# Moving the attention-mask ("barred") computation from the scalar engine to the vector engine, with a shorter edge count on the tensor engine and a new tile and bank schedule

A Trainium2 kernel in raw Bass, reviewed for correctness before it was run.

## The reference

~~~python
import numpy as np
import jax
import jax.numpy as jnp
def _softmax(x, axis=-1):
    return jax.nn.softmax(x, axis=axis)
def _gelu(x):
    return jax.nn.gelu(x, approximate=True)
def _silu(x):
    return jax.nn.silu(x)
def _sigmoid(x):
    return jax.nn.sigmoid(x)
def _layernorm(x, axis=-1, eps=1e-05):
    m = jnp.mean(x, axis=axis, keepdims=True)
    v = jnp.var(x, axis=axis, keepdims=True)
    return (x - m) / jnp.sqrt(v + eps)
def _scatter_add(tgt, idx, src, axis=0):
    return tgt.at[idx].add(src)
def _segment_sum(src, seg, n):
    return jax.ops.segment_sum(src, seg, n)
kernel_name = 'mk_adj_preln_d2_adj_r2_ecfc8c'
def setup_inputs(seed: int=0):
    np.random.seed(seed)
    _w = jnp.asarray
    def _rec_inputs():
        import jax
        import jax.numpy as jnp
        _gk = jax.random.key(seed)
        x = -0.0005146 + 1 * jax.random.normal(jax.random.fold_in(_gk, 1), (8, 1024, 128), jnp.float32)
        _a = jax.random.bernoulli(jax.random.fold_in(_gk, 2), 0.0078125, (8, 1024, 1024))
        adj = _a.astype(jnp.int32)
        return (x, adj)
    x, adj = _rec_inputs()
    def _L0_gnn_setup():
        import jax, jax.numpy as jnp
        import numpy as np
        B, N, C, OUT, S = (4, 1024, 128, 128, 25)
        DENSITY = 0.008
        key = jax.random.key(seed)
        kA, kX, kW = jax.random.split(key, 3)
        A = jax.random.bernoulli(kA, DENSITY, (B, N, N)).astype(jnp.int32)
        X = jax.random.normal(kX, (B, N, C), dtype=jnp.float32)
        W = jax.random.normal(kW, (2 * C, OUT), dtype=jnp.float32) * np.float32(1.0 / np.sqrt(2 * C))
        b = jnp.zeros((OUT,), dtype=jnp.float32)
        return {'A': A, 'X': X, 'W': W, 'b': b}
    _L0_gnn_all = _L0_gnn_setup()
    _L0_gnn_in = {k: v for k, v in _L0_gnn_all.items() if k in ('W', 'b')}
    del _L0_gnn_all
    def _L1_gnn_setup():
        import jax, jax.numpy as jnp
        import numpy as np
        DIM = 128
        HEADS = 8
        HEAD_DIM = DIM // HEADS
        DFF = 4 * DIM
        EPS = 1e-05
        def _layernorm(x, g, b):
            m = jnp.mean(x, axis=-1, keepdims=True)
            v = jnp.mean(jnp.square(x - m), axis=-1, keepdims=True)
            return (x - m) * jax.lax.rsqrt(v + EPS) * g + b
        key = jax.random.key(seed)
        ks = jax.random.split(key, 12)
        B, N = (8, 512)
        s = 1.0 / np.sqrt(DIM)
        x = jax.random.normal(ks[0], (B, N, DIM), dtype=jnp.float32)
        adj = jax.random.randint(ks[1], (B, N, N), 0, 2, dtype=jnp.int32)
        return {'x': x, 'adj': adj, 'Wqkv': jax.random.normal(ks[2], (3 * DIM, DIM), jnp.float32) * s, 'bqkv': jnp.zeros((3 * DIM,), jnp.float32), 'Wo': jax.random.normal(ks[3], (DIM, DIM), jnp.float32) * s, 'bo': jnp.zeros((DIM,), jnp.float32), 'ln1_g': jnp.ones((DIM,), jnp.float32), 'ln1_b': jnp.zeros((DIM,), jnp.float32), 'W1': jax.random.normal(ks[4], (DFF, DIM), jnp.float32) * s, 'b1': jnp.zeros((DFF,), jnp.float32), 'W2': jax.random.normal(ks[5], (DIM, DFF), jnp.float32) * (1.0 / np.sqrt(DFF)), 'b2': jnp.zeros((DIM,), jnp.float32), 'ln2_g': jnp.ones((DIM,), jnp.float32), 'ln2_b': jnp.zeros((DIM,), jnp.float32)}
    _L1_gnn_all = _L1_gnn_setup()
    _L1_gnn_in = {k: v for k, v in _L1_gnn_all.items() if k in ('Wqkv', 'bqkv', 'Wo', 'bo', 'ln1_g', 'ln1_b', 'W1', 'b1', 'W2', 'b2', 'ln2_g', 'ln2_b')}
    del _L1_gnn_all
    return {'x': x, 'adj': adj, 'L0_gnn_W': _L0_gnn_in['W'], 'L0_gnn_b': _L0_gnn_in['b'], 'L1_gnn_Wqkv': _L1_gnn_in['Wqkv'], 'L1_gnn_bqkv': _L1_gnn_in['bqkv'], 'L1_gnn_Wo': _L1_gnn_in['Wo'], 'L1_gnn_bo': _L1_gnn_in['bo'], 'L1_gnn_ln1_g': _L1_gnn_in['ln1_g'], 'L1_gnn_ln1_b': _L1_gnn_in['ln1_b'], 'L1_gnn_W1': _L1_gnn_in['W1'], 'L1_gnn_b1': _L1_gnn_in['b1'], 'L1_gnn_W2': _L1_gnn_in['W2'], 'L1_gnn_b2': _L1_gnn_in['b2'], 'L1_gnn_ln2_g': _L1_gnn_in['ln2_g'], 'L1_gnn_ln2_b': _L1_gnn_in['ln2_b']}
def reference(x, adj, L0_gnn_W, L0_gnn_b, L1_gnn_Wqkv, L1_gnn_bqkv, L1_gnn_Wo, L1_gnn_bo, L1_gnn_ln1_g, L1_gnn_ln1_b, L1_gnn_W1, L1_gnn_b1, L1_gnn_W2, L1_gnn_b2, L1_gnn_ln2_g, L1_gnn_ln2_b):
    import jax
    import jax.numpy as jnp
    def _L0_gnn_ref(A, X, W, b):
        import jax, jax.numpy as jnp
        import numpy as np
        B, N, C, OUT, S = (4, 1024, 128, 128, 25)
        DENSITY = 0.008
        mask = A != 0
        neg_inf = jnp.float32(-jnp.inf)
        pri = -jnp.arange(N, dtype=jnp.float32)
        scores = jnp.where(mask, pri, neg_inf)
        vals, idx = jax.lax.top_k(scores, S)
        valid = vals > neg_inf
        feats = jax.vmap(lambda x, i: x[i])(X, idx)
        feats = jnp.where(valid[..., None], feats, neg_inf)
        agg = feats.max(axis=2)
        degree = mask.sum(axis=-1)
        agg = jnp.where((degree <= S)[..., None], jnp.maximum(agg, 0.0), agg)
        h = jnp.concatenate([X, agg], axis=-1)
        out = jax.nn.relu(jnp.einsum('bnf,fo->bno', h, W) + b)
        return out
    def _L1_gnn_ref(x, adj, Wqkv, bqkv, Wo, bo, ln1_g, ln1_b, W1, b1, W2, b2, ln2_g, ln2_b):
        import jax, jax.numpy as jnp
        import numpy as np
        DIM = 128
        HEADS = 8
        HEAD_DIM = DIM // HEADS
        DFF = 4 * DIM
        EPS = 1e-05
        def _layernorm(x, g, b):
            m = jnp.mean(x, axis=-1, keepdims=True)
            v = jnp.mean(jnp.square(x - m), axis=-1, keepdims=True)
            return (x - m) * jax.lax.rsqrt(v + EPS) * g + b
        B, N, _ = x.shape
        eye = jnp.eye(N, dtype=bool)[None]
        allowed = (adj > 0) | (jnp.swapaxes(adj, 1, 2) > 0) | eye
        qkv = x @ Wqkv.T + bqkv
        q, k, v = jnp.split(qkv, 3, axis=-1)
        def heads(t):
            return t.reshape(B, N, HEADS, HEAD_DIM).transpose(0, 2, 1, 3)
        q, k, v = (heads(q), heads(k), heads(v))
        scale = 1.0 / np.sqrt(HEAD_DIM)
        scores = jnp.einsum('bhqd,bhkd->bhqk', q * scale, k)
        scores = jnp.where(allowed[:, None], scores, -jnp.inf)
        attn = jax.nn.softmax(scores, axis=-1)
        ctx = jnp.einsum('bhqk,bhkd->bhqd', attn, v)
        ctx = ctx.transpose(0, 2, 1, 3).reshape(B, N, DIM)
        attn_out = ctx @ Wo.T + bo
        x = _layernorm(x + attn_out, ln1_g, ln1_b)
        ff = jax.nn.relu(x @ W1.T + b1) @ W2.T + b2
        x = _layernorm(x + ff, ln2_g, ln2_b)
        return x
    h = jnp.maximum(_layernorm(x, axis=-1), 0.0)
    x = x + _L0_gnn_ref(adj, h, L0_gnn_W, L0_gnn_b)
    h = jnp.maximum(_layernorm(x, axis=-1), 0.0)
    x = x + _L1_gnn_ref(h, adj, L1_gnn_Wqkv, L1_gnn_bqkv, L1_gnn_Wo, L1_gnn_bo, L1_gnn_ln1_g, L1_gnn_ln1_b, L1_gnn_W1, L1_gnn_b1, L1_gnn_W2, L1_gnn_b2, L1_gnn_ln2_g, L1_gnn_ln2_b)
    return x
_drawn_inputs = setup_inputs
def setup_inputs(seed=0):
    import zlib
    import numpy as np
    out = dict(_drawn_inputs(seed))
    spreads = {'L0_gnn_b': (0.0, 0.1),
     'L1_gnn_bqkv': (0.0, 0.1),
     'L1_gnn_bo': (0.0, 0.1),
     'L1_gnn_ln1_g': (1.0, 0.2),
     'L1_gnn_ln1_b': (0.0, 0.1),
     'L1_gnn_b1': (0.0, 0.298),
     'L1_gnn_b2': (0.0, 0.1),
     'L1_gnn_ln2_g': (1.0, 0.2),
     'L1_gnn_ln2_b': (0.0, 0.1)}
    factors = {}
    for name, (base, spread) in spreads.items():
        noise = np.random.default_rng([zlib.crc32(name.encode()), seed]).standard_normal(out[name].shape)
        drawn = base * np.exp(spread * noise) if base else spread * noise
        out[name] = jnp.asarray(drawn.astype(out[name].dtype))
    for name, factor in factors.items():
        out[name] = (out[name] * factor).astype(out[name].dtype)
    return out
~~~

## The kernel before

This version passed the check below.

Parts that the change does not touch are left out, as marked.

~~~python
import concourse.bass as bass
from concourse import mybir
from contextlib import ExitStack
fp32 = mybir.dt.float32
bf16 = mybir.dt.bfloat16
fp16 = mybir.dt.float16
i32 = mybir.dt.int32
ALU = mybir.AluOpType
ACT = mybir.ActivationFunctionType
AX = mybir.AxisListType
B, N, C = 8, 1024, 128
P = 128
T = N // P
HALF = N // 2
TH = T // 2
S = 25
LW = 32
DEST, COUNT = 25, 26
HEADS, D = 8, 16
DFF = 4 * C
FC = DFF // P
EPS = 1e-5
SCALE = 1.0 / D ** 0.5
MASKED = -float(2 ** 100)
GROUP = 4
SPAN = P // GROUP
VW = D + 1
UNITS = 4
STEPS = UNITS * T
SAFE = 60.0 / SCALE
CHUNKS = 8
CW = N // CHUNKS
MAGIC = float(0x5F3759DF)
NA = 13
BASE = [16, 11, 10, 9, 8, 7, 6, 5]
CUTS = [[18, 20, S], [12, S], [11, S], [10, S], [9, S], [8, S], [7, S], [6, S]]
L0B, BO, B12, BV = range(4)
G2, B2R = range(2)
PROJECTIONS = [(0, 0, 0), (1, 0, 0), (1, 0, 1), (0, 1, 0), (1, 1, 0), (1, 1, 1), (0, 0, 1), (0, 1, 1)]
FAR_AT = {0: [(0, 0), (1, 1)], 1: [(2, 0)], 2: [(3, 1), (4, 0)], 4: [(5, 1)], 5: [(6, 2)], 6: [(7, 2)]}
NEAR_AT = {17: [(0, 2), (1, 0)], 20: [(2, 2)], 21: [(3, 2)], 23: [(4, 2)], 24: [(5, 2), (6, 0)], 25: [(7, 2)]}
HID_AT = {9: [(0, 0), (1, 1)], 10: [(2, 0), (3, 1)], 13: [(4, 1), (5, 2)], 14: [(6, 1), (7, 2)]}
FFN_AT = {11: (0, 0), 12: (0, 1), 15: (1, 0), 16: (1, 1)}
PROJ_AT = {26: [(0, 0), (1, 1)], 27: [(2, 0), (3, 1)], 28: [(4, 2), (5, 0)], 29: [(6, 1), (7, 2)]}
MASK_AT = {7: 0, 9: 1, 11: 2, 13: 3, 15: 4, 17: 5, 19: 6, 21: 7}
AGGS = 4
class Chain:
    def __init__(self, eng, sem):
        self.eng, self.sem, self.n = eng, sem, 0
    def step(self, ins):
        ins.then_inc(self.sem, 1)
        self.n += 1
    def settle(self):
        self.eng.wait_ge(self.sem, self.n)
    def link(self, ins):
        self.step(ins)
        self.settle()
def program(nc, x, adj, L0_W, L0_b, Wqkv, bqkv, Wo, bo, ln1_g, ln1_b, W1, b1, W2, b2, ln2_g, ln2_b, out):
    h_rows = nc.dram_tensor("h_rows", [B * (N + 1), C], fp32).ap()
    lists = [nc.dram_tensor("neighbour_lists%d" % k, [N, LW], i32).ap() for k in range(2)]
    pooled = [nc.dram_tensor("pooled_rows%d" % k, [N, C], fp32).ap() for k in range(2)]
    ctx = ExitStack()
    with ctx:
        def sb(name, shape, dt=fp32):
            return ctx.enter_context(nc.sbuf_tensor(name, shape, dt))
        def sem(name):
            return ctx.enter_context(nc.semaphore(name))
        identf = sb("identf", [P, P])
        identb = sb("identb", [P, P], bf16)
        negident = sb("negident", [P, P], bf16)
        before = sb("before", [P, P], bf16)
# ... lines 72 to 126 left out
        y2 = h2T[:, :].rearrange("p (t c) -> p t c", t=T)
        q_near = sb("q_near", [P, 2, HALF])
        q_far = sb("q_far", [P, 2, 2, HALF])
        k_g0 = sb("k_g0", [P, N])
        k_g1 = sb("k_g1", [P, 2, N])
# ... lines 132 to 152 left out
        sc = ctx.enter_context(nc.psum_tensor("sc", [P, 4, HALF], fp32))
        cb = ctx.enter_context(nc.psum_tensor("cb", [P, HALF], fp32))
        m = ctx.enter_context(nc.psum_tensor("m", [P, 3, HALF], fp32))
# ... lines 156 to 235 left out
        ADJ = [s_adj_in0, s_adj_in1]
        VA = [s_va_in0, s_va_in1]
        VA_LOADS = 16 * (2 * GROUP - 1)
        W_LOADS = 16 * (1 + 3 + 1 + FC + 1 + 2 + 5 + 2 * 2 * GROUP + FC + 2)
# ... lines 240 to 265 left out
        with nc.Block() as block:
            @block.sync
            def _(sp):
# ... lines 269 to 308 left out
                def turn_values(f, hg):
                    sp.wait_ge(s_v_sb, 2 * f + 2)
                    if f:
                        sp.wait_ge(s_pv, STEPS * f - (0 if hg else T))
                    for a in range(GROUP):
                        at = a * SPAN
# ... lines 315 to 466 left out
            def _(dve):
                ch = Chain(dve, s_chain)
                def moments(src, st, mv, tiles=(0, T)):
                    for t in range(*tiles):
                        ch.step(nc.vector.bn_stats(st[:, t, :], src(t)))
# ... lines 472 to 474 left out
                    ch.settle()
                def inverse_roots(mv, w, tiles=(0, T)):
                    k = slice(*tiles)
                    mv, w = mv[:, k, :], w[:, :, k]
# ... lines 479 to 512 left out
                def list_tile(l, t):
                    dve.wait_ge(ADJ[t % 2], 16 * (TH * l + t // 2 + 1))
                    nc.vector.scalar_tensor_tensor(out=keys[:, t, :], in0=adj_t[:, t % 2, :], scalar=0.0, in1=prio[:, :],
                                                   op0=ALU.not_equal, op1=ALU.mult).then_inc(s_adj_used, 1)
                    dve.wait_ge(s_adj_used, l * T + t + 1)
                    for c in range(CHUNKS):
                        ch.step(nc.vector.max(cand[:, t, 8 * c:8 * c + 8], keys[:, t, c * CW:(c + 1) * CW]))
                def merge_pair(t0):
                    pair = (t0, t0 + 1)
                    done = dict.fromkeys(pair, ch.n)
                    for k in range(4):
                        for t in pair:
                            dve.wait_ge(s_chain, done[t])
                            src = left[:, t % 2, :] if k else cand[:, t, :]
                            ch.step(nc.vector.max(vals[:, t, 8 * k:8 * k + 8], src))
                            done[t] = ch.n
                        if k < 3:
                            for t in pair:
                                dve.wait_ge(s_chain, done[t])
                                src = left[:, t % 2, :] if k else cand[:, t, :]
                                ch.step(nc.vector.match_replace(out=left[:, t % 2, :], in_to_replace=vals[:, t, 8 * k:8 * k + 8], in_values=src, imm_value=0.0))
# ... lines 534 to 556 left out
                def make_lists(r):
                    ch.link(nc.vector.tensor_scalar(rprod[:, :, 0:S], vals[:, :, 0:S], 0.0, None, ALU.is_gt))
                    ch.link(nc.vector.tensor_reduce(cnt[:, :], rprod[:, :, 0:S], AX.X, ALU.add))
                    levels = level[:, :].rearrange("p (a v) -> p a v", a=1).to_broadcast([P, T, COUNT])
                    counts = cnt[:, :].rearrange("p (t a) -> p t a", a=1).to_broadcast([P, T, COUNT])
                    ch.step(nc.vector.tensor_tensor(above[:, :, :], counts, levels, ALU.is_gt))
                    ch.link(nc.vector.tensor_tensor(onehot[:, :, :], counts, levels, ALU.is_equal))
                    ch.link(nc.vector.tensor_reduce(rprod[:, 0, :], above[:, :, :].rearrange("p t v -> p v t"), AX.X, ALU.add))
                    nc.vector.tensor_copy(abovesum[:, :], rprod[:, 0, :]).then_inc(s_rank_in, 1)
                    if r:
                        dve.wait_ge(s_lists_out, 16 * T * r)
                    ch.step(nc.vector.tensor_scalar(lst[:, :, 0:S], vals[:, :, 0:S], -1.0, float(N + r * (N + 1)), ALU.mult, ALU.add))
                    ch.step(nc.vector.tensor_copy(lst[:, :, DEST:DEST + 1], node_i[:, :].rearrange("p (t a) -> p t a", a=1)))
                    nc.vector.tensor_copy(lst[:, :, COUNT:COUNT + 1], cnt[:, :].rearrange("p (t a) -> p t a", a=1)).then_inc(s_ranks, 1)
                def list_ranks(r):
                    dve.wait_ge(s_rank_counts, r + 1)
                    dve.wait_ge(s_ranks, 2 * r + 1)
                    ch.settle()
                    ch.link(nc.vector.tensor_tensor(rprod[:, :, :], m[:, 2, 0:T * COUNT].rearrange("p (t v) -> p t v", t=T), onehot[:, :, :], ALU.mult))
                    ch.link(nc.vector.tensor_reduce(cnt[:, :], rprod[:, :, :], AX.X, ALU.add))
                    nc.vector.tensor_copy(rank_i[:, :], cnt[:, :]).then_inc(s_ranks, 1)
# ... lines 578 to 614 left out
                    with dve.Else():
                        dve.sem_inc(s_chain, ch.n - at)
                    ch.settle()
                    dve.sem_inc(s_pooled, 1)
                def context(g, u):
                    qh, hg = divmod(u, 2)
                    dve.wait_ge(s_ctx_rows, UNITS * g + u + 1)
                    c = m[:, 2, :].rearrange("p (t g d) -> p t g d", t=TH, g=GROUP)
                    ch.link(nc.vector.reciprocal(rden[:, :, :], c[:, :, :, D]))
                    rd = rden[:, :, :].rearrange("p t (g a) -> p t g a", a=1).to_broadcast([P, TH, GROUP, D])
                    o = ctxn[:, qh * TH:(qh + 1) * TH, hg * GROUP * D:(hg + 1) * GROUP * D].rearrange("p t (g d) -> p t g d", d=D)
                    nc.vector.tensor_tensor(o, c[:, :, :, 0:D], rd, ALU.mult).then_inc(s_ctxn, 1)
                def residual(p):
                    for h in range(2):
                        dve.wait_ge(s_proj_ready, 2 * p + h + 1)
                        k = slice(h * TH, (h + 1) * TH)
                        nc.vector.scalar_tensor_tensor(out=y[:, k, :], in0=h2[:, p % 2, k, :], scalar=0.0,
                                                       in1=m[:, h, :].rearrange("p (t c) -> p t c", t=TH), op0=ALU.max, op1=ALU.add).then_inc(s_y_ready, 1)
                    dve.wait_ge(s_y_ready, 2 * p + 2)
                    moments(lambda t: y[:, t, :], st3, mv3)
                    ch.link(inverse_roots(mv3, nw3))
                    for t in range(T):
                        nc.vector.tensor_scalar(y[:, t, :], y[:, t, :], nw3[:, 4, t:t + 1], nw3[:, 3, t:t + 1], ALU.mult, ALU.add).then_inc(s_n_ready, 1)
                def finish(p, h):
                    tiles = (h * TH, (h + 1) * TH)
                    k = slice(*tiles)
                    def ffn(t):
                        return m[:, h, t % TH * C:(t % TH + 1) * C]
                    dve.wait_ge(s_ffn_ready, 2 * p + h + 1)
                    moments(ffn, st4, mv4, tiles)
                    ch.link(inverse_roots(mv4, nw4, tiles))
                    dve.wait_ge(s_qk_ready, 8 * min(p + 2, B))
                    if p:
                        dve.wait_ge(s_out_stored, 32 * p)
                    for t in range(*tiles):
                        nc.vector.tensor_scalar(y2[:, t, :], ffn(t), nw4[:, 4, t:t + 1], nw4[:, 3, t:t + 1], ALU.mult, ALU.add).then_inc(s_ffn_used, 1)
                    dve.wait_ge(s_ffn_used, T * p + (h + 1) * TH)
                    ch.link(nc.vector.tensor_tensor(y2[:, k, :], y2[:, k, :], rows[:, G2:G2 + 1, :].to_broadcast([P, TH, C]), ALU.mult))
                    dve.wait_ge(s_x1b, p + 1)
                    nc.vector.tensor_tensor(y2[:, k, :], y2[:, k, :], x1[:, p % 2, k, :], ALU.add).then_inc(s_out_ready, 1)
                def linear(f):
# ... lines 656 to 664 left out
                    for h in range(2):
                        for t in range(h * TH, (h + 1) * TH):
                            last = nc.vector.tensor_scalar(h2[:, f % 2, t, :], x1[:, f % 2, t, :], nw2[:, 4, t:t + 1], nw2[:, 3, t:t + 1], ALU.mult, ALU.add)
                        last.then_inc(s_h2_ready, 1)
                def largest(f):
                    def amax_of(j, a, g, v):
                        ch.step(nc.vector.tensor_reduce(amax[:, a, g, j:j + 1], v, AX.X, ALU.max, apply_absolute_value=True))
                    dve.wait_ge(s_qk_sb, 8 * f + 3)
                    amax_of(0, 0, 0, q_near[:, 0, :])
                    amax_of(0, 1, 0, k_g0[:, 0:HALF])
                    amax_of(1, 1, 0, k_g0[:, HALF:N])
                    dve.wait_ge(s_qk_sb, 8 * f + 6)
                    amax_of(0, 0, 1, q_near[:, 1, :])
                    amax_of(0, 1, 1, k_g1[:, f % 2, 0:HALF])
                    amax_of(1, 1, 1, k_g1[:, f % 2, HALF:N])
                def largest_rest(f):
                    def amax_of(j, a, g, v):
                        ch.step(nc.vector.tensor_reduce(amax[:, a, g, j:j + 1], v, AX.X, ALU.max, apply_absolute_value=True))
                    dve.wait_ge(s_qk_sb, 8 * f + 8)
                    amax_of(1, 0, 0, q_far[:, f % 2, 0, :])
                    amax_of(1, 0, 1, q_far[:, f % 2, 1, :])
                    ch.settle()
                    ch.link(nc.vector.tensor_reduce(pmax[:, :, :], amax[:, :, :, :], AX.X, ALU.max))
                    nc.vector.tensor_tensor(prod[:, :], pmax[:, 0, :], pmax[:, 1, :], ALU.mult).then_inc(s_prod_ready, 1)
                    dve.wait_ge(s_flag_row, f + 1)
                    ch.link(nc.vector.tensor_reduce(nflag[0:1, :], m[0:1, 2, 0:HEADS], AX.X, ALU.max))
                    nc.vector.tensor_scalar(nflag_i[0:1, f % 2:f % 2 + 1], nflag[0:1, :], SAFE, None, ALU.is_gt).then_inc(s_nflag, 1)
                def wide_maxima(g, qh):
# ... lines 693 to 696 left out
                    with dve.If(wide > 0):
# ... lines 698 to 701 left out
                        dve.wait_ge(s_gmax, at + count)
                        nc.vector.tensor_scalar(shift[:, :], shift[:, :], -1.0, None, ALU.mult).then_inc(s_gshift, 1)
                        dve.wait_ge(s_gshift_row, 2 * g + qh + 1)
                        nc.vector.tensor_copy(shf[:, :], sc[0:count, 0, 0:P]).then_inc(s_gshift, 1)
                    with dve.Else():
                        dve.sem_inc(s_gmax, count)
                        dve.sem_inc(s_gshift, 2)
                setup()
                for s in range(-3, B + 1):
                    g, p, f, r, l = s, s - 1, s + 1, s + 2, s + 3
                    if live(g):
                        wide_maxima(g, 0)
                    if live(f):
                        pool_tile(f, 3)
                    if live(p):
                        context(p, 3)
                    if live(r):
                        find_crowded()
                        crowded_tiles(r)
                        make_lists(r)
                    if live(f):
                        pool_tile(f, 4)
                    if live(p):
                        residual(p)
                    if live(f):
                        pool_tile(f, 5)
                    if live(r):
                        list_ranks(r)
                    if s == -2:
                        bias_tiles()
                    if live(l):
                        list_tile(l, 0)
                    if live(f):
                        pool_tile(f, 6)
                    if live(g):
                        context(g, 0)
                    if live(l):
                        dve.wait_ge(s_x_in, 16 * (l + 1))
                        moments(lambda t: xh[:, t, :], st1, mv1)
                        inverse_roots(mv1, nw1).then_inc(s_rstd1, 1)
                        list_tile(l, 1)
                        merge_pair(0)
                    late = live(f) and not live(g)
                    if live(l) and not late:
                        list_tile(l, 2)
                        list_tile(l, 3)
                        merge_pair(2)
                    if live(f):
                        pool_tile(f, 7)
                    if live(p):
                        finish(p, 0)
                    if live(g):
                        wide_maxima(g, 1)
                    if live(p):
                        finish(p, 1)
                    if live(g):
                        context(g, 1)
                    if live(f):
                        linear(f)
                    if live(r):
                        pool_tile(r, 0)
                    if live(l) and not late:
                        list_tile(l, 4)
                    if live(r):
                        pool_tile(r, 1)
                    if live(g):
                        context(g, 2)
                    if live(l) and not late:
                        list_tile(l, 5)
                        merge_pair(4)
                    if live(f):
                        largest(f)
                    if live(l) and not late:
                        list_tile(l, 6)
                    if live(r):
                        pool_tile(r, 2)
                    if live(f):
                        largest_rest(f)
                    if live(l) and late:
                        for t in range(2, T - 2, 2):
                            list_tile(l, t)
                            list_tile(l, t + 1)
                            merge_pair(t)
                        list_tile(l, 6)
                    if live(l):
                        list_tile(l, 7)
                        merge_pair(6)
            @block.scalar
            def _(act):
                def setup():
                    act.wait_ge(s_setup, 3)
                    for a in range(2):
                        act.wait_ge(s_wT_ready, 1)
                        nc.scalar.activation(wqk[:, a, :, :].rearrange("p g (h w) -> p (g h) w", h=GROUP)[:, :, 0:D],
                                             sc[:, 0, a * C:(a + 1) * C].rearrange("p (h d) -> p h d", d=D), ACT.Copy)
                    nc.scalar.activation(wv[:, :], sc[:, 0, 2 * C:3 * C], ACT.Copy)
                    nc.scalar.activation(woT[:, :], sc[:, 0, 3 * C:4 * C], ACT.Copy).then_inc(s_wT_sb, 1)
                    act.wait_ge(s_wT_ready, 2)
                    nc.scalar.activation(stage_w1, sc[:, 1, :], ACT.Copy)
                    nc.scalar.activation(w1T[:, :], sc[:, 1, :], ACT.Copy, scale=g1c[:, 0:1]).then_inc(s_wT_sb, 1)
                    act.wait_ge(s_wT_ready, 3)
                    nc.scalar.activation(w2T[:, :, :], sc[:, 2, :].rearrange("p (c o) -> p c o", c=FC), ACT.Copy).then_inc(s_wT_sb, 1)
                def half_out(dst, bank, ready, n, done, func=ACT.Copy):
                    act.wait_ge(ready, n)
                    nc.scalar.activation(dst, m[:, bank, :], func).then_inc(done, 1)
                def halves_out(dst, g, ready, done, func=ACT.Copy):
                    for h in range(2):
                        half_out(dst[:, h * HALF:(h + 1) * HALF], h, ready, 2 * g + h + 1, done, func)
                def bar(g, kt, bank, half, counts, done):
                    act.wait_ge(counts, T * g + kt + 1)
                    nc.scalar.activation(barred[:, kt, half * HALF:(half + 1) * HALF], m[:, bank, :], ACT.Relu, bias=1.0, scale=-1.0).then_inc(done, 1)
                def exps(g, n):
                    i = STEPS * g + n
                    for pair in range(2):
                        act.wait_ge(s_scores, 2 * i + pair + 1)
                        if i >= 2 and pair == 0:
                            act.wait_ge(s_pv, i - 1)
                        nc.scalar.activation(probs[:, i % 2, 2 * pair:2 * pair + 2, :], sc[:, 2 * pair:2 * pair + 2, :], ACT.Exp, scale=SCALE).then_inc(s_probs, 1)
                def context_out(g, u):
                    act.wait_ge(s_pv, STEPS * g + T * (u + 1))
                    if UNITS * g + u:
                        act.wait_ge(s_ctx_rows, UNITS * g + u)
                    nc.scalar.activation(ctx_raw[:, :], cb[:, :], ACT.Copy).then_inc(s_ctx_sb, 1)
                def load_mask_tile(i):
                    f, t = divmod(i, T)
                    act.dma_start(adj_m[:, :], adj[f, t * P:(t + 1) * P, :]).then_inc(s_mask_in, 16)
                def mask_tile(f, t):
                    i = T * f + t
                    act.wait_ge(s_mask_in, 16 * (i + 1))
                    nc.scalar.activation(m1[:, t, :], adj_m[:, :], ACT.Relu).then_inc(s_m1_ready, 1)
                    if i + 1 < B * T:
                        act.wait_ge(s_m1_ready, i + 1)
                        load_mask_tile(i + 1)
                def first_norm(l, t):
                    if t == 0:
                        act.wait_ge(s_rstd1, l + 1)
                    nc.scalar.activation(xh[:, t, :], xh[:, t, :], ACT.Relu, bias=nw1[:, 3, t:t + 1], scale=nw1[:, 4, t:t + 1]).then_inc(s_h_ready, 1)
                def hidden(p, c, bank):
                    half, k = divmod(c, FC)
                    act.wait_ge(s_hid_ready, 2 * FC * p + c + 1)
                    if half and k == 0:
                        act.wait_ge(s_ffn_ready, 2 * p + 1)
                    nc.scalar.activation(hid[:, k, :], m[:, bank, :], ACT.Relu, bias=b1c[:, k:k + 1]).then_inc(s_hid_sb, 1)
                def projection(f, j, bank):
                    a, hg, _h = PROJECTIONS[j]
                    act.wait_ge(s_qk_ready, 8 * f + j + 1)
                    nc.scalar.activation(projected(j, f), m[:, bank, :], ACT.Identity, bias=bqk[:, a, hg:hg + 1]).then_inc(s_qk_sb, 1)
                def value_rows(f, h):
                    act.wait_ge(s_v_ready, 2 * f + h + 1)
                    if f and h == 0:
                        act.wait_ge(s_va_in0, VA_LOADS * f)
                        act.wait_ge(s_va_in1, VA_LOADS * f)
                    nc.scalar.activation(v_rows[:, :, h * TH:(h + 1) * TH, 0:D].rearrange("p g t d -> p t g d"),
                                         m[:, h, :].rearrange("p (t g d) -> p t g d", t=TH, d=D), ACT.Copy).then_inc(s_v_sb, 1)
                setup()
                act.wait_ge(s_setup_dve, 2)
                load_mask_tile(0)
                for s in range(-3, B + 1):
                    g, p, f, r, l = s, s - 1, s + 1, s + 2, s + 3
                    for n in range(STEPS):
                        if live(g):
                            exps(g, n)
                        if n == 0 and live(p):
                            context_out(p, 3)
                        if n in (8, 16, 24) and live(g):
                            context_out(g, n // T - 1)
                        if live(g):
                            for kt, bank in FAR_AT.get(n, ()):
                                bar(g, kt, bank, 1, s_far_counts, s_far_ready)
                        if n == 3 and live(p):
                            halves_out(turned, p, s_ctxT_ready, s_ctxT_sb)
                        if n == 8 and live(p):
                            halves_out(turned, p, s_nT_ready, s_nT_sb)
                        if live(p):
                            for c, bank in HID_AT.get(n, ()):
                                hidden(p, c, bank)
                        if live(f) and n in MASK_AT:
                            mask_tile(f, MASK_AT[n])
                        if live(l) and n in (22, 23):
                            for t in range((n - 22) * TH, (n - 21) * TH):
                                first_norm(l, t)
                        if live(f):
                            if n in (18, 19):
                                h = n - 18
                                half_out(hT[:, h * HALF:(h + 1) * HALF], 0, s_hT_ready, 2 * f + h + 1, s_hT_sb)
                            for kt, bank in NEAR_AT.get(n, ()):
                                bar(f, kt, bank, 0, s_near_counts, s_near_ready)
                            if n == 20:
                                halves_out(aT, f, s_aT_ready, s_aT_sb)
                            if n == 25:
                                if p >= 0:
                                    act.wait_ge(s_out_stored, 32 * (p + 1))
                                halves_out(h2T, f, s_h2T_ready, s_h2T_sb, ACT.Relu)
                            if n == 30:
                                value_rows(f, 0)
                                value_rows(f, 1)
                            for j, bank in PROJ_AT.get(n, ()):
                                projection(f, j, bank)
            @block.tensor
            def _(pe):
                freed = [None, None, None]
# ... lines 903 to 905 left out
                def bias_rows(bank, j):
                    nc.tensor.matmul(m[:, bank, :], onesb[:, :], bias_t[:, j:j + 1, :].to_broadcast([P, TH, C]), start=True, stop=False)
                def transposes(bank, src, done):
                    refill(bank)
                    for t in range(TH):
                        last = nc.tensor.transpose(m[:, bank, t * C:(t + 1) * C], src[:, t, :], identf[:, :])
                    last.then_inc(done, 1)
                def setup():
                    pe.wait_ge(s_w_in, W_LOADS)
                    pe.wait_ge(s_setup, 3)
                    for g in range(3):
                        for j in range(4):
                            k = 4 * g + j
                            last = nc.tensor.transpose(sc[:, g, j * C:(j + 1) * C], wstage[:, k * C:(k + 1) * C], identf[:, :])
                        last.then_inc(s_wT_ready, 1)
                    pe.wait_ge(s_wT_sb, 3)
                    for c in range(FC):
                        last = nc.tensor.matmul(m[:, 0, c:c + 1], stage_w1[:, c * P:(c + 1) * P], g1c[:, 1:2], start=True, stop=True)
                    last.then_inc(s_b1_ready, 1)
                    freed[0] = (s_bias_ready, 1)
                def count_edges(f, kt, bank, half, counts):
                    pe.wait_ge(s_m1_ready, T * f + (T if half else max(kt + 1, TH)))
                    refill(bank)
                    o = m[:, bank, :]
                    nc.tensor.matmul(o, identb[:, :], m1[:, kt, half * HALF:(half + 1) * HALF], start=True, stop=False)
                    if kt // TH == half:
                        a = kt % TH * P
                        nc.tensor.matmul(o[:, a:a + P], identb[:, :], identb[:, :], start=False, stop=False)
                    for j in range(TH):
                        last = nc.tensor.matmul(o[:, j * P:(j + 1) * P], m1[:, half * TH + j, kt * P:(kt + 1) * P], identb[:, :],
                                                start=False, stop=(j == TH - 1))
                    last.then_inc(counts, 1)
                def rank_counts(r):
                    pe.wait_ge(s_rank_in, r + 1)
                    refill(2)
                    for t in range(T):
                        o = m[:, 2, t * COUNT:(t + 1) * COUNT]
                        nc.tensor.matmul(o, onesb[:, :], abovesum[:, :], start=True, stop=False)
                        for e in range(t):
                            nc.tensor.matmul(o, onesb[:, :], onehot[:, e, :], start=False, stop=False)
                        last = nc.tensor.matmul(o, before[:, :], onehot[:, t, :], start=False, stop=True)
                    last.then_inc(s_rank_counts, 1)
                    freed[2] = (s_ranks, 2 * (r + 1))
                def wide_scores(g, qh, hint):
                    i0 = STEPS * g + 2 * T * qh
                    if i0:
                        pe.wait_ge(s_probs, 2 * i0)
# ... lines 953 to 962 left out
                def wide_pass(g, qh):
                    count = HEADS * TH
                    at = (2 * g + qh) * count
                    pe.wait_ge(s_far_ready if qh else s_near_ready, T * (g + 1))
                    for i in range(count):
                        h, tq = divmod(i, TH)
# ... lines 969 to 972 left out
                        for kt in range(T):
                            o = sc[:, 2 * (i % 2) + kt // TH, kt % TH * P:(kt % TH + 1) * P]
                            nc.tensor.matmul(o, q[a:a + SPAN, tq * P:(tq + 1) * P], keys_of(h // GROUP, g, kt)[a:a + SPAN, :], start=True, stop=False)
                            cols = slice(qh * HALF + tq * P, qh * HALF + (tq + 1) * P)
                            for c in range(GROUP):
                                b = (c + h) % GROUP
                                last = nc.tensor.matmul(o[:, c * SPAN:(c + 1) * SPAN], barred[:, kt, cols], negident[:, b * SPAN:(b + 1) * SPAN],
                                                        start=False, stop=(c == GROUP - 1))
                        last.then_inc(s_gscores, 1)
                    pe.wait_ge(s_gshift, 4 * g + 2 * qh + 1)
                    nc.tensor.transpose(sc[0:count, 0, 0:P], shift[:, :], identf[:, :]).then_inc(s_gshift_row, 1)
                    pe.wait_ge(s_shift_in, 16 * HEADS * (2 * g + qh + 1))
                    pe.br("ready_%d_%d" % (g, qh))
                def scores(g, n):
                    i = STEPS * g + n
                    u, kt = divmod(n, T)
                    qh, hg = divmod(u, 2)
# ... lines 990 to 993 left out
                    if u == 0:
                        pe.wait_ge(s_near_ready, T * g + kt + 1)
                    if u == 2:
                        pe.wait_ge(s_far_ready, T * g + kt + 1)
                    k, q = keys_of(hg, g, kt), queries_of(hg, g, qh)
                    for a in range(GROUP):
                        part = slice(a * SPAN, (a + 1) * SPAN)
                        nc.tensor.matmul(sc[:, a, :], k[part, :], q[part, :], start=True, stop=False)
                    for a in range(GROUP):
                        for c in range(GROUP):
                            b = slice((c + a) % GROUP * SPAN, ((c + a) % GROUP + 1) * SPAN)
                            last = nc.tensor.matmul(sc[c * SPAN:(c + 1) * SPAN, a, :], negident[b, b], barred[b, kt, qh * HALF:(qh + 1) * HALF],
                                                    start=False, stop=True)
                        if a % 2:
                            last.then_inc(s_scores, 1)
                def contexts(i):
                    g, n = divmod(i, STEPS)
                    u, kt = divmod(n, T)
                    pe.wait_ge(s_probs, 2 * i + 2)
                    if i == 0:
                        pe.wait_ge(s_setup_dve, 1)
                    if n in (0, T):
                        pe.wait_ge(VA[u], VA_LOADS * (g + 1))
                    if kt == 0 and UNITS * g + u:
                        pe.wait_ge(s_ctx_sb, UNITS * g + u)
                    for a in range(GROUP):
                        last = nc.tensor.matmul(cb[a * SPAN:a * SPAN + VW, :], va[:, u % 2, a, kt, :], probs[:, i % 2, a, :],
                                                start=(kt == 0), stop=(kt == T - 1))
                    last.then_inc(s_pv, 1)
# ... lines 1023 to 1038 left out
                def hidden(p, c, bank):
                    half, k = divmod(c, FC)
                    pe.wait_ge(s_nT_sb, 2 * p + half + 1)
                    refill(bank)
                    nc.tensor.matmul(m[:, bank, :], w1T[:, k * P:(k + 1) * P], turned[:, half * HALF:(half + 1) * HALF], start=True, stop=True).then_inc(s_hid_ready, 1)
                    freed[bank] = (s_hid_sb, 2 * FC * p + c + 1)
                def forward(p, half, part):
                    if part == 0:
                        refill(half)
                        bias_rows(half, B12)
                    pe.wait_ge(s_hid_sb, 2 * FC * p + (half + 1) * FC)
                    for t in range(2 * part, 2 * part + 2):
                        o = m[:, half, t * C:(t + 1) * C]
# ... lines 1052 to 1080 left out
                def projection(f, j, bank):
# ... lines 1082 to 1084 left out
                    if a == 0:
                        nc.tensor.matmul(m[:, bank, :], wqk[:, a, hg, :], half, start=True, stop=True).then_inc(s_qk_ready, 1)
                    else:
                        tiles = half.rearrange("p (t n) -> p t n", t=TH)
# ... lines 1089 to 1098 left out
                for s in range(-3, B + 1):
                    g, p, f, r, l = s, s - 1, s + 1, s + 2, s + 3
                    for n in range(STEPS):
# ... lines 1102 to 1135 left out
                        if live(r):
                            if n == 3:
                                pe.wait_ge(s_full_ready, r + 1)
                                refill(2)
                                nc.tensor.transpose(m[0:1, 2, 0:P], full[:, 0:1], identf[:, :]).then_inc(s_full_rows, 1)
                                freed[2] = (s_rank_in, r + 1)
                            if n == 7:
# ... lines 1143 to 1175 left out
_INS = ['x', 'adj', 'L0_gnn_W', 'L0_gnn_b', 'L1_gnn_Wqkv', 'L1_gnn_bqkv', 'L1_gnn_Wo', 'L1_gnn_bo', 'L1_gnn_ln1_g', 'L1_gnn_ln1_b',
        'L1_gnn_W1', 'L1_gnn_b1', 'L1_gnn_W2', 'L1_gnn_b2', 'L1_gnn_ln2_g', 'L1_gnn_ln2_b']
_OUTS = [((B, N, C), 'float32')]
def kernel(**inputs):
# ... lines 1180 to 1185 left out
    for name in _INS:
        a = _np.ascontiguousarray(inputs[name])
        arrays[f"in_{name}_dram"] = a
        args.append(nc.dram_tensor(f"in_{name}_dram", a.shape, _mybir.dt.from_np(a.dtype), kind="ExternalInput").ap())
    for i, (shape, dtype) in enumerate(_OUTS):
        dt = _mybir.dt.from_np(_np.dtype(dtype))
        args.append(nc.dram_tensor(f"out_{i}_dram", shape, dt, kind="ExternalOutput").ap())
# ... lines 1193 to 1196 left out
~~~

## The change

The change takes the sixteen mask evacuations per graph off the scalar engine, which also carries the exponentials, and gives them to the vector engine. The tensor engine now counts only the transposed edges and the diagonal. The direct edges enter through `in1=m1[:, kt, cols]` of one `scalar_tensor_tensor` that computes `-counts >= m1`, which saves a 512-column matmul per tile. `FAR_AT` and `NEAR_AT` are spread over more steps and mostly use bank 2. New waits keep `m1` and `barred` from being overwritten while they are still read.

~~~diff
--- before.py
+++ after.py
@@ -36,13 +36,15 @@
 CUTS = [[18, 20, S], [12, S], [11, S], [10, S], [9, S], [8, S], [7, S], [6, S]]
 L0B, BO, B12, BV = range(4)
 G2, B2R = range(2)
 PROJECTIONS = [(0, 0, 0), (1, 0, 0), (1, 0, 1), (0, 1, 0), (1, 1, 0), (1, 1, 1), (0, 0, 1), (0, 1, 1)]
-FAR_AT = {0: [(0, 0), (1, 1)], 1: [(2, 0)], 2: [(3, 1), (4, 0)], 4: [(5, 1)], 5: [(6, 2)], 6: [(7, 2)]}
-NEAR_AT = {17: [(0, 2), (1, 0)], 20: [(2, 2)], 21: [(3, 2)], 23: [(4, 2)], 24: [(5, 2), (6, 0)], 25: [(7, 2)]}
+FAR_AT = {0: [(0, 0), (1, 1)], 2: [(2, 0), (3, 1)], 4: [(4, 2)], 6: [(5, 2)], 9: [(6, 2)], 11: [(7, 2)]}
+NEAR_AT = {17: [(0, 2)], 19: [(1, 2)], 20: [(2, 2)], 21: [(3, 2)], 23: [(4, 2)], 24: [(5, 2)], 27: [(6, 2)], 30: [(7, 2)]}
 HID_AT = {9: [(0, 0), (1, 1)], 10: [(2, 0), (3, 1)], 13: [(4, 1), (5, 2)], 14: [(6, 1), (7, 2)]}
 FFN_AT = {11: (0, 0), 12: (0, 1), 15: (1, 0), 16: (1, 1)}
 PROJ_AT = {26: [(0, 0), (1, 1)], 27: [(2, 0), (3, 1)], 28: [(4, 2), (5, 0)], 29: [(6, 1), (7, 2)]}
+FAR_BANK = {kt: bank for pairs in FAR_AT.values() for kt, bank in pairs}
+NEAR_BANK = {kt: bank for pairs in NEAR_AT.values() for kt, bank in pairs}
 MASK_AT = {7: 0, 9: 1, 11: 2, 13: 3, 15: 4, 17: 5, 19: 6, 21: 7}
 AGGS = 4
 class Chain:
     def __init__(self, eng, sem):
@@ -623,8 +625,24 @@
                     ch.link(nc.vector.reciprocal(rden[:, :, :], c[:, :, :, D]))
                     rd = rden[:, :, :].rearrange("p t (g a) -> p t g a", a=1).to_broadcast([P, TH, GROUP, D])
                     o = ctxn[:, qh * TH:(qh + 1) * TH, hg * GROUP * D:(hg + 1) * GROUP * D].rearrange("p t (g d) -> p t g d", d=D)
                     nc.vector.tensor_tensor(o, c[:, :, :, 0:D], rd, ALU.mult).then_inc(s_ctxn, 1)
+                def bar_far(g, *tiles):
+                    if g:
+                        dve.wait_ge(s_scores, 2 * STEPS * g)
+                    for kt in tiles:
+                        dve.wait_ge(s_far_counts, T * g + kt + 1)
+                        bar(kt, 1, FAR_BANK[kt]).then_inc(s_far_ready, 1)
+                def bar_near(f, *tiles):
+                    if f:
+                        dve.wait_ge(s_scores, 2 * (STEPS * (f - 1) + 2 * T))
+                    for kt in tiles:
+                        dve.wait_ge(s_near_counts, T * f + kt + 1)
+                        bar(kt, 0, NEAR_BANK[kt]).then_inc(s_near_ready, 1)
+                def bar(kt, half, bank):
+                    cols = slice(half * HALF, (half + 1) * HALF)
+                    return nc.vector.scalar_tensor_tensor(out=barred[:, kt, cols], in0=m[:, bank, :], scalar=-1.0, in1=m1[:, kt, cols],
+                                                          op0=ALU.mult, op1=ALU.is_ge)
                 def residual(p):
                     for h in range(2):
                         dve.wait_ge(s_proj_ready, 2 * p + h + 1)
                         k = slice(h * TH, (h + 1) * TH)
@@ -710,32 +728,42 @@
                 for s in range(-3, B + 1):
                     g, p, f, r, l = s, s - 1, s + 1, s + 2, s + 3
                     if live(g):
                         wide_maxima(g, 0)
+                        bar_far(g, 0, 1)
                     if live(f):
                         pool_tile(f, 3)
+                    if live(g):
+                        bar_far(g, 2, 3)
                     if live(p):
                         context(p, 3)
                     if live(r):
                         find_crowded()
                         crowded_tiles(r)
                         make_lists(r)
                     if live(f):
                         pool_tile(f, 4)
+                    if live(g):
+                        bar_far(g, 4)
                     if live(p):
                         residual(p)
+                    if live(g):
+                        bar_far(g, 5)
                     if live(f):
                         pool_tile(f, 5)
                     if live(r):
                         list_ranks(r)
                     if s == -2:
                         bias_tiles()
                     if live(l):
                         list_tile(l, 0)
+                    if live(g):
+                        bar_far(g, 6)
                     if live(f):
                         pool_tile(f, 6)
                     if live(g):
                         context(g, 0)
+                        bar_far(g, 7)
                     if live(l):
                         dve.wait_ge(s_x_in, 16 * (l + 1))
                         moments(lambda t: xh[:, t, :], st1, mv1)
                         inverse_roots(mv1, nw1).then_inc(s_rstd1, 1)
@@ -753,20 +781,28 @@
                     if live(g):
                         wide_maxima(g, 1)
                     if live(p):
                         finish(p, 1)
+                    if live(f):
+                        bar_near(f, 0)
                     if live(g):
                         context(g, 1)
                     if live(f):
+                        bar_near(f, 1, 2, 3)
                         linear(f)
+                        bar_near(f, 4)
                     if live(r):
                         pool_tile(r, 0)
                     if live(l) and not late:
                         list_tile(l, 4)
+                    if live(f):
+                        bar_near(f, 5)
                     if live(r):
                         pool_tile(r, 1)
                     if live(g):
                         context(g, 2)
+                    if live(f):
+                        bar_near(f, 6)
                     if live(l) and not late:
                         list_tile(l, 5)
                         merge_pair(4)
                     if live(f):
@@ -776,8 +812,9 @@
                     if live(r):
                         pool_tile(r, 2)
                     if live(f):
                         largest_rest(f)
+                        bar_near(f, 7)
                     if live(l) and late:
                         for t in range(2, T - 2, 2):
                             list_tile(l, t)
                             list_tile(l, t + 1)
@@ -806,11 +843,8 @@
                     nc.scalar.activation(dst, m[:, bank, :], func).then_inc(done, 1)
                 def halves_out(dst, g, ready, done, func=ACT.Copy):
                     for h in range(2):
                         half_out(dst[:, h * HALF:(h + 1) * HALF], h, ready, 2 * g + h + 1, done, func)
-                def bar(g, kt, bank, half, counts, done):
-                    act.wait_ge(counts, T * g + kt + 1)
-                    nc.scalar.activation(barred[:, kt, half * HALF:(half + 1) * HALF], m[:, bank, :], ACT.Relu, bias=1.0, scale=-1.0).then_inc(done, 1)
                 def exps(g, n):
                     i = STEPS * g + n
                     for pair in range(2):
                         act.wait_ge(s_scores, 2 * i + pair + 1)
@@ -827,8 +861,10 @@
                     act.dma_start(adj_m[:, :], adj[f, t * P:(t + 1) * P, :]).then_inc(s_mask_in, 16)
                 def mask_tile(f, t):
                     i = T * f + t
                     act.wait_ge(s_mask_in, 16 * (i + 1))
+                    if f and t == 0:
+                        act.wait_ge(s_far_ready, T * f)
                     nc.scalar.activation(m1[:, t, :], adj_m[:, :], ACT.Relu).then_inc(s_m1_ready, 1)
                     if i + 1 < B * T:
                         act.wait_ge(s_m1_ready, i + 1)
                         load_mask_tile(i + 1)
@@ -864,11 +900,8 @@
                         if n == 0 and live(p):
                             context_out(p, 3)
                         if n in (8, 16, 24) and live(g):
                             context_out(g, n // T - 1)
-                        if live(g):
-                            for kt, bank in FAR_AT.get(n, ()):
-                                bar(g, kt, bank, 1, s_far_counts, s_far_ready)
                         if n == 3 and live(p):
                             halves_out(turned, p, s_ctxT_ready, s_ctxT_sb)
                         if n == 8 and live(p):
                             halves_out(turned, p, s_nT_ready, s_nT_sb)
@@ -883,10 +916,8 @@
                         if live(f):
                             if n in (18, 19):
                                 h = n - 18
                                 half_out(hT[:, h * HALF:(h + 1) * HALF], 0, s_hT_ready, 2 * f + h + 1, s_hT_sb)
-                            for kt, bank in NEAR_AT.get(n, ()):
-                                bar(f, kt, bank, 0, s_near_counts, s_near_ready)
                             if n == 20:
                                 halves_out(aT, f, s_aT_ready, s_aT_sb)
                             if n == 25:
                                 if p >= 0:
@@ -926,15 +957,14 @@
                 def count_edges(f, kt, bank, half, counts):
                     pe.wait_ge(s_m1_ready, T * f + (T if half else max(kt + 1, TH)))
                     refill(bank)
                     o = m[:, bank, :]
-                    nc.tensor.matmul(o, identb[:, :], m1[:, kt, half * HALF:(half + 1) * HALF], start=True, stop=False)
-                    if kt // TH == half:
-                        a = kt % TH * P
-                        nc.tensor.matmul(o[:, a:a + P], identb[:, :], identb[:, :], start=False, stop=False)
                     for j in range(TH):
+                        loops = half * TH + j == kt
                         last = nc.tensor.matmul(o[:, j * P:(j + 1) * P], m1[:, half * TH + j, kt * P:(kt + 1) * P], identb[:, :],
-                                                start=False, stop=(j == TH - 1))
+                                                start=True, stop=not loops)
+                        if loops:
+                            last = nc.tensor.matmul(o[:, j * P:(j + 1) * P], identb[:, :], identb[:, :], start=False, stop=True)
                     last.then_inc(counts, 1)
                 def rank_counts(r):
                     pe.wait_ge(s_rank_in, r + 1)
                     refill(2)
~~~

## The check

The check is the build for the chip, then a run in the instruction-level simulator with its race detector on. The run must end, and the outputs must be finite and agree with the reference within bounds. The ways it can end:

A. it passes
B. a data race: two accesses to the same memory (SBUF, PSUM or DRAM) that nothing orders, a PSUM bank conflict among them
C. a semaphore race: a wait that different increments can meet, or an increment or clear that is not ordered with a wait and can change what the wait sees
D. deadlock or hang: instructions wait on each other for ever, whether the build finds the cycle, the simulator stops, or the run times out
E. NaN or inf turns up in an output or on the way
F. wrong values: finite, but they differ from the reference by more than the check allows
G. a read of memory that was never written or still holds another tile's data, or an access out of bounds
H. the build refuses the kernel: no space, an operand or instruction that the hardware rules do not allow, or a check of the builder such as low-precision accumulation
I. the chip stops the program with an error

## The review, before the run

**Reuse of `m1` (least trusted).** The vector engine now reads `m1[:, kt, cols]` in `bar_far(g, ...)`, so the scalar engine may not write the next graph's mask before those reads finish. The new line is `if f and t == 0: act.wait_ge(s_far_ready, T * f)`. As an ordering it is correct: the eighth far increment of graph g = f-1 comes after all near and far reads of that graph. Through `s_far_counts` it also covers the tensor engine's reads.

The doubt is when the wait is reached. `MASK_AT` still begins with `7: 0`, so the scalar engine reaches it at n = 7. Take s = 0, where g = 0, f = 1 and p is not live:

- The scalar engine finishes `exps(0, 7)`, enters `mask_tile(1, 0)` and waits for `s_far_ready >= 8`.
- Only the vector engine raises `s_far_ready`, once per tile. The eighth increment is `bar_far(g, 7)`, placed directly after `context(g, 0)`.
- `context(0, 0)` first runs `dve.wait_ge(s_ctx_rows, UNITS * g + u + 1)`, which is `s_ctx_rows >= 1`.
- The first context rows are made from `ctx_raw`. The scalar engine writes that buffer in `context_out(0, 0)`, under `if n in (8, 16, 24) and live(g)`, so at n = 8.
- The scalar queue is in order and is still held at n = 7.

The cycle is closed: scalar n = 7 → `bar_far(0, 7)` → `context(0, 0)` → context rows → scalar n = 8.

A second cycle runs through the tensor engine. Far tiles 6 and 7 are now counted at n = 9 and n = 11. `sc` holds one step of scores in its four banks, so the scores of step 9 need the exponentials of step 8, which are behind the same wait. The line that waits in `scores` is not shown, but the single buffer forces it. The first cycle does not need this one.

In the old version the last far bar was at n = 6 on the scalar engine itself, one step before `mask_tile` at n = 7. The new `FAR_AT` ends at 11 and `MASK_AT` did not move. At s = -1, f is 0 and the wait is skipped, so the prologue passes it and the stop comes at s = 0.

**A second doubtful order.** `bar_near(f, 7)` comes after `largest_rest(f)`, which waits for `s_flag_row` and reads bank 2. Near tile 7 is counted into bank 2 at n = 30. If the flag row refills bank 2 after that count, this would also block. The tensor-engine lines are hidden, so this stays open.

**Reuse of `barred`: safe.** `bar_far` waits for `2 * STEPS * g` scores, all of the previous graph. `bar_near` waits for `2 * (STEPS * (f - 1) + 2 * T)`, which covers units 0 and 1, the only steps of `scores` that read the near half.

**`m1` read after write: safe.** The tensor engine waits for `s_m1_ready` up to `max(kt + 1, TH)` or T before counting. The vector engine waits for those counts, so the order carries over.

**Written-bits in PSUM: safe.** Each 128-column block now has `start=True`, which clears the bits of the whole bank. The Trainium skill page "PSUM — Partial Sum Buffer" says a start clears bits and leaves data. The only accumulating matmul, the diagonal, directly follows the start of its own block, so no open group is lost.

**Values: safe.** Counts are the transposed edge plus the diagonal. `-counts >= m1` holds only when both are zero, as did `Relu(1 - sum)`. Negative zero compares equal to zero.

**Operands: safe.** There is one PSUM input and one SBUF input, all on 128 partitions, as in `residual`.

**Semaphore counts: safe.** Near and far each still rise by eight per graph, now from the vector engine alone.

**Bank sharing.** `FAR_BANK` and `NEAR_BANK` are derived from the schedule tables, so the vector engine reads the bank named there. Refills appear to be gated by the ready semaphores, though those lines are hidden.

Chances: A 3%, B 2%, C 1%, D 91%, E 0%, F 1%, G 1%, H 1%, I 0%.
Forecast: D.

## The result

The version deadlocked.

~~~text
DeadlockException: Deadlock detected!
simulate(): machine quiescent with 29 timeline(s) still parked — deadlock:
  core 0 I-152: parked on SemWait { wait: SyncWait { sync_type: semaphore, id: 111, ant_name: Some("adj_used"), wait_mode: sem_ge_imm, wait_value: Some(19), wait_reg: None }, receive_overhead_ns: 0 }
  core 0 I-17417: parked on SemWait { wait: SyncWait { sync_type: semaphore, id: 233, ant_name: Some("scores"), wait_mode: sem_ge_imm, wait_value: Some(1), wait_reg: None }, receive_overhead_ns: 8 }
  core 0 I-17419: parked on DeviceAcquire { device: Engine { engine: Activation, component: WAIT_STAGE }, role: OTHER, parts: DeviceParts { mask: 65535, mode: 0 } }
  core 0 I-17421: parked on DeviceAcquire { device: Engine { engine: Activation, component: WAIT_STAGE }, role: OTHER, parts: DeviceParts { mask: 65535, mode: 0 } }
  core 0 I-17423: parked on DeviceAcquire { device: Engine { engine: Activation, component: WAIT_STAGE }, role: OTHER, parts: DeviceParts { mask: 65535, mode: 0 } }
  core 0 I-17425: parked on DeviceAcquire { device: Engine { engine: Activation, component: WAIT_STAGE }, role: OTHER, parts: DeviceParts { mask: 65535, mode: 0 } }
  core 0 I-19797: parked on DeviceAcquire { device: Engine { engine: PE, component: WAIT_STAGE }, role: OTHER, parts: DeviceParts { mask: 65535, mode: 0 } }
  core 0 I-19797: parked on SemWait { wait: SyncWait { sync_type: semaphore, id: 232, ant_name: Some("near_ready"), wait_mode: sem_ge_imm, wait_value: Some(8), wait_reg: None }, receive_overhead_ns: 29 }
  core 0 I-19798: parked on DeviceAcquire { device: Engine { engine: PE, component: WAIT_STAGE }, role: OTHER, parts: DeviceParts { mask: 65535, mode: 0 } }
  core 0 I-19801: parked on DeviceAcquire { device: Engine { engine: PE, component: WAIT_STAGE }, role: OTHER, parts: DeviceParts { mask: 65535, mode: 0 } }
  core 0 I-2283: parked on SemWait { wait: SyncWait { sync_type: semaphore, id: 198, ant_name: Some("pooled"), wait_mode: sem_ge_imm, wait_value: Some(12), wait_reg: None }, receive_overhead_ns: 8 }
  core 0 I-9129: parked on SemWait { wait: SyncWait { sync_type: semaphore, id: 222, ant_name: Some("flag_row"), wait_mode: sem_ge_imm, wait_value: Some(1), wait_reg: None }, receive_overhead_ns: 7 }
  core 0 I-9131: parked on DeviceAcquire { device: Engine { engine: DVE, component: WAIT_STAGE }, role: OTHER, parts: DeviceParts { mask: 65535, mode: 0 } }
  core 0 I-9133: parked on DeviceAcquire { device: Engine { engine: DVE, component: WAIT_STAGE }, role: OTHER, parts: DeviceParts { mask: 65535, mode: 0 } }
[cut]
~~~

## The repair

A later version passed the same check. Against the failing version:

~~~diff
--- before.py
+++ after.py
@@ -806,20 +806,20 @@
                         list_tile(l, 5)
                         merge_pair(4)
                     if live(f):
                         largest(f)
                     if live(l) and not late:
                         list_tile(l, 6)
                     if live(r):
                         pool_tile(r, 2)
                     if live(f):
+                        bar_near(f, 7)
                         largest_rest(f)
-                        bar_near(f, 7)
                     if live(l) and late:
                         for t in range(2, T - 2, 2):
                             list_tile(l, t)
                             list_tile(l, t + 1)
                             merge_pair(t)
                         list_tile(l, 6)
                     if live(l):
                         list_tile(l, 7)
                         merge_pair(6)
@@ -856,20 +856,20 @@
                     if UNITS * g + u:
                         act.wait_ge(s_ctx_rows, UNITS * g + u)
                     nc.scalar.activation(ctx_raw[:, :], cb[:, :], ACT.Copy).then_inc(s_ctx_sb, 1)
                 def load_mask_tile(i):
                     f, t = divmod(i, T)
                     act.dma_start(adj_m[:, :], adj[f, t * P:(t + 1) * P, :]).then_inc(s_mask_in, 16)
                 def mask_tile(f, t):
                     i = T * f + t
                     act.wait_ge(s_mask_in, 16 * (i + 1))
-                    if f and t == 0:
-                        act.wait_ge(s_far_ready, T * f)
+                    if f:
+                        act.wait_ge(s_far_ready, T * (f - 1) + (t + 1 if t < TH else T))
                     nc.scalar.activation(m1[:, t, :], adj_m[:, :], ACT.Relu).then_inc(s_m1_ready, 1)
                     if i + 1 < B * T:
                         act.wait_ge(s_m1_ready, i + 1)
                         load_mask_tile(i + 1)
                 def first_norm(l, t):
                     if t == 0:
                         act.wait_ge(s_rstd1, l + 1)
                     nc.scalar.activation(xh[:, t, :], xh[:, t, :], ACT.Relu, bias=nw1[:, 3, t:t + 1], scale=nw1[:, 4, t:t + 1]).then_inc(s_h_ready, 1)
                 def hidden(p, c, bank):
~~~

## Which parts matter

Each of these was run through the same check:

- only the part of the repair at lines 815 to 816 (from `largest_rest(f)`) of the failing version: deadlocked, as before
- only the part of the repair at lines 865 to 866 (from `if f and t == 0:`) of the failing version: deadlocked, as before

## Why

The failing version holds two independent waiting cycles. The tool's message shows the first one reached. The runs of parts show that both must go.

**First cycle: vector engine against tensor engine, in trip s = -1.**

In the vector engine's code the order is `largest_rest(f)` and then `bar_near(f, 7)`. Inside `largest_rest` stands `dve.wait_ge(s_flag_row, f + 1)`, and the line after it reads the flag row from `m[0:1, 2, 0:HEADS]`, which is bank 2. `bar_near(f, 7)` raises the eighth near increment of graph f.

On the tensor engine, `NEAR_AT` now counts near tile 7 into bank 2 at step 30. The flag row uses the same bank after that. Before writing it, the tensor engine must wait until the near tile has been read.

So the vector engine waits for the flag row, and the tensor engine waits for a read that stands behind that wait.

The dump agrees:

- I-9129 waits for `flag_row` with value 1. That is f = 0, so s = -1.
- I-19797 waits for `near_ready` with value 8, which is `bar_near(0, 7)`.
- `adj_used` with value 19 is `l * T + t + 1` for l = 2, t = 2. In the `late` trip s = -1 that tile follows `largest_rest`, so it was never issued.
- The scalar engine waits for `scores` with value 1, its first exponential of trip s = 0, so it is a bystander. This also rules out the tensor engine standing at step 7 of `scores`, where `T * g + kt + 1` is 8 as well.

In the old version the scalar engine read near tile 7 at step 25, and no flag-row wait stood in front of that read.

**Second cycle: scalar engine against vector engine, in trip s = 0.**

The scalar engine reaches `mask_tile(1, 0)` at step 7, and `context_out(0, 0)` comes at step 8. The mask tile waits for `T * f` = 8 far increments.

In the vector engine's order, `context(g, 0)` precedes `bar_far(g, 7)`, the eighth increment. `context(0, 0)` waits for `s_ctx_rows`, which needs the context that the scalar engine copies out at step 8.

**The repair.**

- Moving `bar_near(f, 7)` above `largest_rest(f)` removes the first cycle. The bank is read before the vector engine waits for the flag row.
- The new mask wait asks at f = 1 for 1, 2, 3 and 4 far increments at steps 7, 9, 11 and 13. It asks for 8 only from step 15, after the context copy of step 8.

The new mask wait is still a full guard. Tiles 0 to 3 are last read by `bar_far` of the same tile. Tiles 4 to 7 are read by the tensor engine for every far count, so they keep the wait for all eight. This cures the stall without dropping an order, and the repaired version passes with the race detector on.

Each half alone still deadlocked, so both are needed. Neither part of the repair is idle.

**Not settled.** The printed lines do not include the tensor engine's flag-row code or its use of `NEAR_AT`, so it is inferred that I-19797 is its bank-2 refill and that near tile 7 is counted at step 30, before the flag row. The messages of the two part runs are not printed, so that the move alone then stops at `mask_tile(1, 0)` is also inferred.

## On a chip

A chip would hang too: each engine works through its own stream, and neither wait in either cycle can ever be met. This rests on the code's order and on the Trainium skill page "Debugging Trainium Hangs", which lists unsatisfiable sets of semaphore waits among the causes of kernel hangs; no chip run is shown.

## The review in hindsight

The letter was right, but the place it ranked first was not where the machine stopped. The review wrote "the prologue passes it and the stop comes at s = 0". The run stopped in trip s = -1, at the order it called "A second doubtful order" and left open.

The step that decided the letter was laying the scalar engine's step 7 and step 8 beside `context(g, 0)` and `bar_far(g, 7)`. That cycle is real by the code, and it agrees with the run in which the move alone still deadlocked.

That the prologue passes the mask wait was right. The flaw is the step from there to "the stop comes at s = 0", which left out the other waits of the prologue. Printed lines pointed further. `NEAR_AT` moves tile 7 from step 25 to step 30 in bank 2, `largest_rest` reads `m[0:1, 2, 0:HEADS]`, and `bar_near(f, 7)` stands behind that wait. The flag-row step of the tensor engine is among the lines left out, so leaving this one open was fair.

## What to carry to other kernels

When work moves from one engine's queue to another, list every wait that stands before the moved increment in its new queue, and ask whether any of those waits depends on work that itself waits for that same increment. Do this for every bank that is later refilled and for every buffer guard, including the trips that fill the pipeline. If a guard waits for a whole batch, check which reads each tile really needs: a per-tile count can keep the order and break the cycle. Finding one cycle does not end the search, since here two had to be removed.
